# A change to a kernel

A Trainium2 kernel in raw Bass. Each change is traced through the code before it is run; then its result is given, and at the end why.

## The inputs

From the reference program:

~~~python
kernel_name = 'mk_conv_attn_hybrid_d2_conv_nchw512_r2_e1adaa'
~~~

The reference program's inputs, by name, type and shape:

~~~text
x: float32 [4, 256, 32, 32]
L0_conv_wk: float32 [128, 256]
L0_conv_bk: float32 [128]
L0_conv_wv: float32 [128, 256]
L0_conv_bv: float32 [128]
L0_conv_wq: float32 [128, 256]
L0_conv_bq: float32 [128]
L0_conv_wwg: float32 [128, 128]
L0_conv_bn1_g: float32 [128]
L0_conv_bn1_b: float32 [128]
L0_conv_bn1_m: float32 [128]
L0_conv_bn1_v: float32 [128]
L0_conv_wout: float32 [256, 128]
L0_conv_bout: float32 [256]
L0_conv_bn2_g: float32 [256]
L0_conv_bn2_b: float32 [256]
L0_conv_bn2_m: float32 [256]
L0_conv_bn2_v: float32 [256]
L1_attn_w_qkv: float32 [256, 768]
L1_attn_w_out: float32 [256, 256]
L1_attn_b_out: float32 [256]
L1_ffn_Wr: float32 [256, 8]
L1_ffn_W1: float32 [8, 256, 1024]
L1_ffn_b1: float32 [8, 1024]
L1_ffn_W2: float32 [8, 1024, 256]
L1_ffn_b2: float32 [8, 256]
~~~

## The kernel

This version passes the check below. Parts that the changes do not touch are left out, as marked.

~~~python
from contextlib import ExitStack
import concourse.bass as bass
from concourse import mybir
F32 = mybir.dt.float32
F16 = mybir.dt.float16
I32 = mybir.dt.int32
ALU = mybir.AluOpType
ACT = mybir.ActivationFunctionType
X_AXIS = mybir.AxisListType.X
P = 128
B, C, N = 4, 256, 1024
CC = C // P
NT = N // P
HALF = 512
IC = 128
HEADS, D = 8, 32
GH = 4
GROUPS = HEADS // GH
QK_ROWS = 3 * D
E, HID = 8, 1024
HC = HID // P
TT = 256
TILES = (2 * B * N) // TT + E - 1
REGION = B * N + TT
TABLE = TILES + 1
LOADS = 26
WSCALE = 64.0
MSCALE = 64.0
WE = 8192
BIG = 3.0e38
EPS = 1e-5
LOAD_GROUP = 16 * 10
MAX_FROM, MAX_EACH = 4, 3
MAX_AT = [[n for n in range(32) if MAX_FROM + n // MAX_EACH == st] for st in range(16)]
FREE = 1
PLACES = ("tk_made st_res1 ln1_kept pv_made fT_made st_v st_res0 rT_kept_v listed "
          "hs_kept st_out0 st_out1 f_kept qhi_kept qlo_kept vt_kept_a vt_kept_v idx_kept "
          "nrm_kept y_kept f_out st_q0 st_q1 y_made st_y0 st_y1 "
          "")
def hybrid_block(nc, x, wk, bk, wv, bv, wq, bq, wwg, bn1_g, bn1_b, bn1_m, bn1_v, wout, bout,
                 bn2_g, bn2_b, bn2_m, bn2_v, w_qkv, w_out, b_out, wr, w1, b1, w2, b2, out):
    ctx = ExitStack()
    def sem(name):
        return ctx.enter_context(nc.semaphore(name))
    def scratch(name, shape, dt):
        return nc.dram_tensor(name, shape, dt, kind="Internal").ap()
    q_hi_d, q_lo_d = scratch("q_hi_d", (B * C, N), F16), scratch("q_lo_d", (B * C, N), F16)
    k_hi_d, k_lo_d = scratch("k_hi_d", (B * C, N), F16), scratch("k_lo_d", (B * C, N), F16)
    v_d = scratch("v_d", (B * N, C), F32)
    res0_d = scratch("res0_d", (B * N, C), F32)
    res1_d = scratch("res1_d", (B * N, C), F32)
    list_d = scratch("list_d", (E * REGION, 2 * C), F16)
    y_d = scratch("y_d", (TILES * TT, C), F32)
    last_d = scratch("last_d", (P, WE), F16)
    with ctx:
        def sb(name, shape, dt):
            return ctx.enter_context(nc.sbuf_tensor(name, shape, dt))
        WB = sb("WB", [P, E, WE], F16)
        WORK = sb("WORK", [P, 17664], F32)
        PP = [ctx.enter_context(nc.psum_tensor(f"PP{i}", [P, 2 * HALF], F32)) for i in range(4)]
        identf = sb("identf", [P, P], F32)
        ident16 = sb("ident16", [P, P], F16)
        below16 = sb("below16", [P, P], F16)
        ones16 = sb("ones16", [P, P], F16)
        onesf = sb("onesf", [P, D], F32)
        wr16 = sb("wr16", [P, CC, 2, E], F16)
        b1c = sb("b1c", [P, E, HC], F32)
        vec = sb("vec", [P, 32], F32)
        small = sb("small", [P, 8, 8], F32)
        bst = sb("bst", [P, NT, 6], F32)
        mv = sb("mv", [P, NT, 2], F32)
        nmax = sb("nmax", [P, NT], F32)
        rsum = sb("rsum", [P, NT], F32)
        rinv = sb("rinv", [P, NT], F32)
        mxp = sb("mxp", [P, 16, 2], F32)
        mx = sb("mx", [P, 2, 16], F32)
        nmr = sb("nmr", [16, P], F16)
        w8 = sb("w8", [P, E], F32)
        ebase = sb("ebase", [P, E], F32)
        pick1 = sb("pick1", [P, B * NT, E], F32)
        pick2 = sb("pick2", [P, B * NT, E], F32)
        rank = sb("rank", [P, B * NT, E], F32)
        gate1 = sb("gate1", [P, B * NT], F32)
        gate2 = sb("gate2", [P, B * NT], F32)
# ... lines 85 to 89 left out
        def word_view(a, n):
            return WORK[:, a:a + n]
        o = [0]
        def take(n):
            o[0] += n
            assert o[0] <= 17664
            return word_view(o[0] - n, n)
        X = take(2048).rearrange("p (c n) -> p c n", c=CC)
        QV = take(2048)
# ... lines 99 to 101 left out
        PA = take(3072)
        prob = [PA[:, i * N:(i + 1) * N] for i in range(3)]
        y1 = PA[:, 0:N]
        VT = PA[:, 0:2048].rearrange("p (t c) -> p t c", t=NT)
        tok = take(2048).rearrange("p (t c) -> p t c", t=NT)
        QS = take(2048)
# ... lines 108 to 124 left out
        QP = take(4096).bitcast(F16).rearrange("p (u f h n) -> p u f h n", u=2, f=2, h=GH)
        KP = take(4096).bitcast(F16).rearrange("p (u h n) -> p u h n", u=2, h=GH)
        VV = take(2048).rearrange("p (u j d) -> p u j d", u=2, j=NT)
        OS = take(2048).rearrange("p (g n) -> p g n", g=GROUPS)
        rin = take(512)
        t1 = take(2048).rearrange("p (t c) -> p t c", t=NT)
        rows = take(2048).bitcast(F16).rearrange("p (t s c) -> p t s c", t=NT, s=2)
        wo_sb = take(512).rearrange("p (c n) -> p c n", c=CC)
        LASTW = WB[:, E - 1, :]
        PR = LASTW.bitcast(F32).rearrange("p (u h n) -> p u h n", u=2, h=GH)
        ln32 = LASTW[:, 0:4096].bitcast(F32).rearrange("p (t c) -> p t c", t=NT)
        lnr = LASTW[:, 4096:8192].rearrange("p (t s n) -> p t s n", t=NT, s=4)
        o[0] = 0
        xs = [take(512).bitcast(F16).rearrange("p (a s c) -> p a s c", a=2, s=2) for _ in range(2)]
        xT = [take(512).bitcast(F16).rearrange("p (s n) -> p s n", s=4) for _ in range(2)]
        hid = [take(2048).rearrange("p (k n) -> p k n", k=HC) for _ in range(2)]
        hs = [take(2048).bitcast(F16).rearrange("p (s k n) -> p s k n", s=2, k=HC) for _ in range(2)]
        ysb = [take(512).rearrange("p (a c) -> p a c", a=2) for _ in range(2)]
        b2b = take(2048).rearrange("p (e c) -> p e c", e=E)
        zero = take(512).bitcast(F16).rearrange("p (a c) -> p a c", a=2)
        TB = take(2048)
        cnt, lists = TB[:, 0:8], TB[:, 8:16]
        incl, start = TB[:, 16:24], TB[:, 24:32]
        thr = TB[:, 32:48]
        seq, seqc = TB[:, 48:88], TB[:, 88:128]
        te, tk = TB[:, 128:168], TB[:, 168:208]
        one8 = TB[:, 208:216]
        cmp = TB[:, 256:256 + TABLE * E].rearrange("p (s e) -> p s e", s=TABLE)
        big = TB[:, 640:640 + 256].rearrange("p (t e) -> p t e", e=E)
        big2 = TB[:, 896:896 + 256].rearrange("p (t e) -> p t e", e=E)
        tile_e = TB[:, 1152:1152 + TABLE].bitcast(I32)
        tile_row = TB[:, 1192:1192 + TABLE].bitcast(I32)
        zrow = TB[:, 1232:1240].bitcast(I32)
        zrowf = TB[:, 1240:1248]
        slot = TB[:, 1248:1312].bitcast(I32).rearrange("p (k t) -> p k t", k=2)
        slotf = TB[:, 1312:1376].rearrange("p (k t) -> p k t", k=2)
        slot_now = TB[:, 1376:1392].bitcast(I32).rearrange("p (k t) -> p k t", k=2)
        o[0] = 0
        yg = [take(2048).rearrange("p (k t c) -> p k t c", k=2, t=4) for _ in range(2)]
        tf = [take(1024).rearrange("p (t c) -> p t c", t=4) for _ in range(2)]
        ob = [take(1024).rearrange("p (c n) -> p c n", c=CC) for _ in range(2)]
        def hidden_bank(k):
            return PP[k // 2 % 2][:, (k % 2) * HALF:(k % 2) * HALF + TT]
        def turned_bank(u):
            return PP[3][:, u * HALF:(u + 1) * HALF].bitcast(F16)
        S = {}
        def s(name):
            if name not in S:
                S[name] = sem(name)
            return S[name]
        for name in ("ld_w ld_x pool_const pe_prep dve_prep act_prep mv_prep "
                     "q_made v_made k_made q_kept v_kept k_kept sc_made max_kept exp_kept ks_kept "
                     "av_made y1_kept cv_made cv_kept x1_kept tk_made tk_kept_a tk_kept_v stat_kept "
                     "sd_kept ln_kept lnT_made lnT_kept_a lnT_kept_v qk_made qhi_kept qlo_kept vt_made "
                     "vt_kept_a vt_kept_v res0_kept st_res0 st_v st_q0 st_q1 "
                     "ld_stage0 ld_stage1 scaled split_hi split_lo st_last wts_split "
                     "ld_g0 ld_g1 ld_nm00 ld_nm01 ld_nm10 ld_nm11 st_made e_kept pv_made nrm_kept "
                     "c_made c_kept nm_kept nmT_made nmr_kept ld_wo ld_res0 pr_made t1_kept stat1_kept "
                     "sd1_kept ln1_kept hi_kept rows_kept rT_made rT_kept_a rT_kept_v lg_made pick_kept "
                     "gexp_kept rk_made idx_kept st_list st_res1 phase_b cnt_made table_kept zero_kept "
                     "ld_last ld_b2 st_zero ld_xs0 ld_xs1 xT_made xT_kept h_made h_kept hs_kept "
                     "y_made y_kept st_y0 st_y1 slot_kept idx_now ld_y0 ld_y1 ld_t0 ld_t1 f_kept "
                     "fT_made f_out st_out0 st_out1 kone_kept scatter_on gather_on listed").split():
            s(name)
        block = ctx.enter_context(nc.Block())
        BQ, BV, BK, G1, BB1, M1, V1, S1, BE1 = range(9)
        BO, G2, BB2, M2, V2, S2, BE2 = (10 + 2 * i for i in range(7))
        @block.sync
        def _(sp):
            for name in PLACES.split():
                sp.sem_inc(s(name), FREE)
            col = lambda a: a.rearrange("(p o) -> p o", o=1)
            n_w = 0
            for dst, src in ((wq_raw, wq), (wv_raw, wv), (wk_raw, wk),
                             (wo_raw, wout.rearrange("(c p) i -> p c i", p=P)), (wwg_raw, wwg),
                             (wqkv_sb, w_qkv.rearrange("(c p) n -> p c n", p=P)),
                             (wr_raw, wr.rearrange("(c p) e -> p c e", p=P)),
                             (bob, b_out.rearrange("(o c) -> o c", o=1).broadcast_to((P, C))),
                             (b1_raw, b1.rearrange("e (k p) -> (e k) p", p=P)),
                             (vec[:, BQ:BQ + 1], col(bq)), (vec[:, BV:BV + 1], col(bv)),
                             (vec[:, BK:BK + 1], col(bk)), (vec[:, G1:G1 + 1], col(bn1_g)),
                             (vec[:, BB1:BB1 + 1], col(bn1_b)), (vec[:, M1:M1 + 1], col(bn1_m)),
                             (vec[:, V1:V1 + 1], col(bn1_v)),
                             *((vec[:, at + c:at + c + 1], col(src[c * P:(c + 1) * P]))
                               for at, src in ((BO, bout), (G2, bn2_g), (BB2, bn2_b), (M2, bn2_m), (V2, bn2_v))
                               for c in range(CC))):
                sp.dma_start(dst, src).then_inc(s("ld_w"), 16)
                n_w += 1
            assert n_w == LOADS
            xv = x.rearrange("b (c p) h w -> b p c (h w)", p=P)
            qk_d = ((q_hi_d, q_lo_d), (k_hi_d, k_lo_d))
            with sp.Fori(0, B) as b:
                sp.wait_ge(s("tk_made"), FREE + b * 2)
                sp.dma_start(X, xv[bass.ds(b, 1)].rearrange("o p c n -> p (o c) n")).then_inc(s("ld_x"), 16)
                sp.wait_ge(s("res0_kept"), b + 1)
                sp.dma_start(res0_d[bass.ds(b * N, N), :].rearrange("(t p) c -> p t c", p=P), tok)\
                  .then_inc(s("st_res0"), 16)
                for u in range(4):
                    sp.wait_ge(s("qlo_kept"), FREE + b * 4 + (u + 1))
                    for k in range(2):
                        dst = qk_d[u // 2][k][bass.ds(b * C + (u % 2) * P, P), :]
                        sp.dma_start(dst, qs[:, u % 2, k, :]).then_inc(s(f"st_q{u % 2}"), 16)
                sp.wait_ge(s("vt_kept_a"), FREE + b + 1)
                sp.wait_ge(s("vt_kept_v"), FREE + b + 1)
                sp.dma_start(v_d[bass.ds(b * N, N), :].rearrange("(t p) c -> p t c", p=P), VT)\
                  .then_inc(s("st_v"), 16)
            sp.wait_ge(s("st_res0"), FREE + 16 * B)
            sp.wait_ge(s("st_q0"), FREE + 64 * B)
            sp.wait_ge(s("st_q1"), FREE + 64 * B)
            sp.wait_ge(s("st_v"), FREE + 16 * B)
            sp.wait_ge(s("vt_made"), 2 * B)
            sp.wait_ge(s("split_lo"), 32)
            sp.dma_start(wo_sb, w_out.rearrange("(c p) n -> p c n", p=P)).then_inc(s("ld_wo"), 16)
            def load_group(b, g, par):
                ld = s(f"ld_g{par}")
                row = b * C + g * P
                for r, src in enumerate((q_hi_d, q_hi_d, q_lo_d)):
                    part = src[bass.ds(row, P), :].rearrange("(h d) (f n) -> d h f n", d=D, f=2)
                    for f in range(2):
                        sp.dma_start(QP[r * D:(r + 1) * D, par, f], part[:, :, f, :]).then_inc(ld, 16)
                for r, src in enumerate((k_hi_d, k_lo_d, k_hi_d)):
                    part = src[bass.ds(row, P), :].rearrange("(h d) n -> d h n", d=D)
                    sp.dma_start(KP[r * D:(r + 1) * D, par], part).then_inc(ld, 16)
                sp.dma_start(VV[:, par], v_d[bass.ds(b * N, N), g * P:(g + 1) * P]
                             .rearrange("(j p) d -> p j d", p=P)).then_inc(ld, 16)
            def store_max(par, f, b_next):
                sp.wait_ge(s("nmr_kept"), b_next)
                sp.dma_start(QP[QK_ROWS:QK_ROWS + 1, par, f].rearrange("o h n -> o (h n)"),
                             nmr[:, :]).then_inc(s(f"ld_nm{par}{f}"), 16)
            load_group(0, 0, 0)
            store_max(0, 0, 1)
            store_max(0, 1, 2)
            with sp.Fori(0, B) as b:
                batches, first_token = sp.snap(FREE + b), sp.snap(b * N)
                sp.wait_ge(s("st_res1"), FREE + b * 16)
                sp.wait_ge(s("ln1_kept"), batches)
                sp.dma_start(t1, res0_d[bass.ds(first_token, N), :].rearrange("(t p) c -> p t c", p=P))\
                  .then_inc(s("ld_res0"), 16)
                for g in range(GROUPS):
                    sp.wait_ge(s("pv_made"), FREE + b * 32 + g * 16)
                    if g == 0:
                        load_group(b, 1, 1)
                    else:
                        load_group((b + 1) % B, 0, 0)
                    for f in range(2):
                        store_max(1 - g, f, b * 4 + (2 * g + f + 3))
                sp.wait_ge(s("t1_kept"), b + 1)
                sp.dma_start(res1_d[bass.ds(b * N, N), :].rearrange("(t p) c -> p t c", p=P), t1)\
                  .then_inc(s("st_res1"), 16)
            sp.wait_ge(s("st_res1"), FREE + 16 * B)
            sp.wait_ge(s("st_last"), 16)
            sp.wait_ge(s("phase_b"), 1)
            sp.dma_start(LASTW, last_d[:, :]).then_inc(s("ld_last"), 16)
            sp.dma_start(b2b, b2.rearrange("(o e) c -> o e c", o=1).broadcast_to((P, E, C)))\
              .then_inc(s("ld_b2"), 16)
            sp.wait_ge(s("table_kept"), 1)
            sp.wait_ge(s("zero_kept"), 1)
            for e in range(E):
                r = sp.value_load(zrow[0:1, e:e + 1], min_val=0, max_val=E * REGION - TT)
                sp.dma_start(list_d[bass.ds(r, TT), :].rearrange("(a p) c -> p a c", p=P), zero)\
                  .then_inc(s("st_zero"), 16)
            sp.wait_ge(s("st_zero"), 16 * E)
            sp.wait_ge(s("st_list"), 16 * 2 * NT * B)
            def load_rows(t, u, n_before):
                r = sp.value_load(tile_row[0:1, t], min_val=0, max_val=E * REGION - TT)
                sp.dma_start(xs[u], list_d[bass.ds(r, TT), :].rearrange("(a p) (s c) -> p a s c", p=P, s=2))\
                  .then_inc(s(f"ld_xs{u}"), 16)
            load_rows(slice(0, 1), 0, 0)
            load_rows(slice(1, 2), 1, 0)
            with sp.Fori(0, (TILES - 1) // 2) as i:
                for u in range(2):
                    sp.wait_ge(s("xT_made"), i * 2 + (u + 1))
                    if u == 0:
                        load_rows(bass.ds(i * 2 + 2, 1), u, None)
                    else:
                        load_rows(bass.ds(i * 2 + 3, 1), u, None)
                    sp.wait_ge(s("y_kept"), FREE + i * 2 + (u + 1))
                    sp.dma_start(y_d[bass.ds(i * (2 * TT) + u * TT, TT), :]
                                 .rearrange("(a p) c -> p a c", p=P), ysb[u]).then_inc(s(f"st_y{u}"), 16)
            sp.wait_ge(s("y_kept"), FREE + TILES)
            sp.dma_start(y_d[(TILES - 1) * TT:TILES * TT, :].rearrange("(a p) c -> p a c", p=P), ysb[0])\
              .then_inc(s("st_y0"), 16)
            ov = out.rearrange("b (c p) h w -> b p c (h w)", p=P)
            with sp.Fori(0, B) as b:
                for f in range(2):
                    sp.wait_ge(s("fT_made"), FREE + b * 2)
                    sp.dma_start(tf[f], res1_d[bass.ds(b * N + f * HALF, HALF), :]
                                 .rearrange("(t p) c -> p t c", p=P)).then_inc(s(f"ld_t{f}"), 16)
                for f in range(2):
                    sp.wait_ge(s("f_out"), FREE + b * 2 + (f + 1))
                    sp.dma_start(ov[bass.ds(b, 1), :, :, f * HALF:(f + 1) * HALF]
                                 .rearrange("o p c n -> p (o c) n"), ob[f]).then_inc(s(f"st_out{f}"), 16)
# ... lines 317 to 319 left out
        def _(pool):
            def one_where(m, op, base):
                pool.affine_select(out=m[:, :], in_=m[:, :], compare_op=op, fill=1.0, base=base,
                                   pattern=[[-1, P]], channel_multiplier=1)
# ... lines 324 to 334 left out
            pool.drain()
            pool.sem_inc(s("pool_const"), 1)
            parts = []
            for e in [E - 1] + list(range(E - 1)):
# ... lines 339 to 343 left out
            def load_part(i):
                dst = stage[:, i % 2, :]
                if parts[i][2] >= 2 * CC * HID:
                    dst = dst.rearrange("p (k n) -> p k n", k=4)
                pool.dma_start(dst, parts[i][1]).then_inc(s(f"ld_stage{i % 2}"), 16)
# ... lines 349 to 364 left out
            with pool.Fori(0, B) as b:
                pool.wait_ge(s("idx_kept"), FREE + b + 1)
                pool.sem_inc(s("scatter_on"), 1)
                for t in range(NT):
                    for k in range(2):
# ... lines 370 to 372 left out
                pool.wait_ge(s("st_list"), (b + 1) * (16 * 2 * NT))
                pool.sem_inc(s("listed"), 1)
            pool.wait_ge(s("phase_b"), 1)
            pool.wait_ge(s("st_res1"), FREE + 16 * B)
            pool.wait_ge(s("st_list"), 16 * 2 * NT * B)
            for k in range(B * N // TT):
# ... lines 379 to 382 left out
            pool.drain()
            pool.sem_inc(s("zero_kept"), 1)
            pool.wait_ge(s("slot_kept"), 1)
            pool.wait_ge(s("st_y0"), FREE + 16 * ((TILES + 1) // 2))
            pool.wait_ge(s("st_y1"), FREE + 16 * (TILES // 2))
            with pool.Fori(0, B) as b:
                pool.wait_ge(s("idx_now"), b + 1)
                for f in range(2):
                    pool.wait_ge(s("f_kept"), FREE + b * 2)
                    pool.sem_inc(s("gather_on"), 1)
                    for t in range(4):
                        for k in range(2):
# ... lines 395 to 399 left out
        def _(act):
# ... lines 401 to 403 left out
            with act.Fori(0, B) as b:
                act.wait_ge(s("q_made"), b + 1)
                act.activation(q_sb, PP[0][:, :], ACT.Identity, bias=vec[:, BQ:BQ + 1]).then_inc(s("q_kept"), 1)
                act.wait_ge(s("st_v"), FREE + b * 16)
                for i in range(NT):
                    act.wait_ge(s("max_kept"), b * NT + (i + 1))
                    if i >= 3:
                        act.wait_ge(s("av_made"), b * NT + (i - 2))
                    act.activation(prob[i % 3], PP[i % 3][:, :], ACT.Exp, bias=nmax[:, i:i + 1],
                                   accum_out=rsum[:, i:i + 1]).then_inc(s("exp_kept"), 1)
                for c in range(CC):
                    act.wait_ge(s("cv_kept"), b * 2 + (c + 1))
                    act.activation(X[:, c], X[:, c], ACT.Relu, bias=vec[:, BE2 + c:BE2 + c + 1])\
                       .then_inc(s("x1_kept"), 1)
                act.wait_ge(s("tk_made"), FREE + b * 2 + 1)
                act.wait_ge(s("st_res0"), FREE + b * 16)
                act.activation(tok[:, 0:4], PP[2][:, :].rearrange("p (t c) -> p t c", t=4), ACT.Copy)\
                   .then_inc(s("tk_kept_a"), 1)
                act.wait_ge(s("stat_kept"), b + 1)
                act.activation(small[:, 2], small[:, 1], ACT.Sqrt).then_inc(s("sd_kept"), 1)
                act.wait_ge(s("lnT_made"), b * 2 + 1)
                act.activation(lnT[:, 0], PP[0][:, :], ACT.Copy).then_inc(s("lnT_kept_a"), 1)
                for u in range(4):
                    act.wait_ge(s("qk_made"), b * 4 + (u + 1))
                    if u >= 2:
                        act.wait_ge(s(f"st_q{u % 2}"), FREE + b * 64 + 32)
                    act.activation(qs[:, u % 2, 0], PP[(u + 2) % 4][:, :], ACT.Copy,
                                   scale=C ** -0.5 if u < 2 else 1.0).then_inc(s("qhi_kept"), 1)
                act.wait_ge(s("vt_made"), b * 2 + 1)
                act.activation(VT[:, 0:4], PP[2][:, :].rearrange("p (t c) -> p t c", t=4), ACT.Copy)\
                   .then_inc(s("vt_kept_a"), 1)
            with act.Fori(0, B) as b:
                act.wait_ge(s("rT_kept_v"), FREE + b)
                for g in range(GROUPS):
                    for st in range(16):
                        if st < 2:
                            act.wait_ge(s("pv_made"), FREE + b * 32 + g * 16)
                        else:
                            act.wait_ge(s("pv_made"), FREE + b * 32 + (g * 16 + st - 1))
                        for pr in range(2):
                            act.wait_ge(s("st_made"), b * 64 + (g * 32 + st * 2 + pr + 1))
                            act.activation(PR[:, st % 2, 2 * pr:2 * pr + 2], PP[pr][:, :]
                                           .rearrange("p (h n) -> p h n", h=2), ACT.Exp).then_inc(s("e_kept"), 1)
                act.wait_ge(s("stat1_kept"), b + 1)
                act.activation(small[:, 2], small[:, 1], ACT.Sqrt).then_inc(s("sd1_kept"), 1)
                act.wait_ge(s("ln1_kept"), FREE + b + 1)
                act.wait_ge(s("listed"), FREE + b)
                act.activation(rows[:, :, 0, :], ln32, ACT.Copy).then_inc(s("hi_kept"), 1)
                act.wait_ge(s("rT_made"), b * 2 + 1)
                act.activation(lnr[:, 0:4], PP[2][:, :].bitcast(F16).rearrange("p (t s n) -> p t s n", t=4, s=4),
                               ACT.Copy).then_inc(s("rT_kept_a"), 1)
                act.wait_ge(s("pick_kept"), b + 1)
                act.activation(rs[:, 2], rs[:, 2], ACT.Exp, scale=1.0 / WSCALE).then_inc(s("gexp_kept"), 1)
            act.wait_ge(s("table_kept"), 1)
            def gelus(t, u, at):
                e = act.value_load(tile_e[0:1, at], min_val=0, max_val=E - 1)
                for k in range(HC):
                    act.wait_ge(s("h_made"), t * HC + (k + 1))
                    act.activation(hid[u][:, k], hidden_bank(k), ACT.Gelu,
                                   bias=b1c[:, bass.ds(e, 1), k], scale=1.0 / WSCALE)\
                       .then_inc(s("h_kept"), 1)
            gelus(0, 0, slice(0, 1))
            with act.Fori(0, (TILES - 1) // 2) as i:
                for u in (1, 0):
                    act.wait_ge(s("hs_kept"), FREE + i * 8 + (0 if u else 4))
                    gelus(i * 2 + (1 if u else 2), u, bass.ds(i * 2 + (1 if u else 2), 1))
            with act.Fori(0, B) as b:
                for f in range(2):
                    act.wait_ge(s("fT_made"), FREE + b * 2 + (f + 1))
                    act.wait_ge(s(f"st_out{f}"), FREE + b * 16)
                    act.activation(ob[f], PP[f][:, :].rearrange("p (c n) -> p c n", c=CC), ACT.Copy)\
                       .then_inc(s("f_out"), 1)
        @block.tensor
        def _(pe):
            def product(dst, pairs, sem_name=None):
                for n, (lhsT, rhs) in enumerate(pairs):
                    mm = pe.matmul(dst, lhsT, rhs, start=(n == 0), stop=(n == len(pairs) - 1))
                if sem_name:
                    mm.then_inc(s(sem_name), 1)
            pe.wait_ge(s("pool_const"), 1)
            pe.wait_ge(s("ld_w"), 16 * LOADS)
            for c in range(CC):
                cols = slice(c * P, (c + 1) * P)
                pe.transpose(PP[0][:, c * P:(c + 1) * P], wq_raw[:, cols], identf[:, :])
                pe.transpose(PP[0][:, 256 + c * P:256 + (c + 1) * P], wv_raw[:, cols], identf[:, :])
                pe.transpose(PP[0][:, 512 + c * P:512 + (c + 1) * P], wo_raw[:, c], identf[:, :])
            pe.transpose(PP[0][:, 896:896 + E * HC], b1_raw, identf[0:E * HC, 0:E * HC])
            pe.transpose(PP[0][:, 768:896], wwg_raw, identf[:, :]).then_inc(s("pe_prep"), 1)
            pe.wait_ge(s("dve_prep"), 1)
            for c in range(CC):
                product(PP[1][:, c * P:(c + 1) * P], [(wk_raw[:, c * P:(c + 1) * P], wwgT)])
            product(PP[1][:, 512:640], [(bkr, wwgT)], "pe_prep")
            pe.wait_ge(s("dve_prep"), 2)
            with pe.Fori(0, B) as b:
                def halves(dst, w, src, sem_name):
                    for h in range(2):
                        n = slice(h * HALF, (h + 1) * HALF)
                        product(dst[:, n], [(w(c), src[:, c, n]) for c in range(CC)],
                                sem_name if h else None)
# ... lines 503 to 512 left out
                def scores(i):
                    if i == 0:
                        pe.wait_ge(s("q_kept"), b + 1)
                        pe.wait_ge(s("v_kept"), b + 1)
                    elif i == 2:
                        pe.wait_ge(s("k_kept"), b + 1)
                    elif i >= 3:
                        pe.wait_ge(s("exp_kept"), b * NT + (i - 2))
                    for h in range(2):
                        product(PP[i % 3][:, h * HALF:(h + 1) * HALF],
                                [(v_sb[:, i * P:(i + 1) * P], q_sb[:, h * HALF:(h + 1) * HALF])],
                                "sc_made" if h else None)
                def weigh(i):
                    pe.wait_ge(s("exp_kept"), b * NT + (i + 1))
                    pe.wait_ge(s("ks_kept"), b * NT + (i + 1))
                    if i == 0:
                        pe.wait_ge(s("vt_kept_v"), FREE + b)
                    for h in range(2):
                        mm = pe.matmul(PP[3][:, h * HALF:(h + 1) * HALF], kTs[:, i % 3],
                                       prob[i % 3][:, h * HALF:(h + 1) * HALF],
                                       start=(i == 0), stop=(i == NT - 1))
                    mm.then_inc(s("av_made"), 1)
# ... lines 535 to 545 left out
                for t in range(NT):
# ... lines 547 to 551 left out
                    if t % 4 == 3:
                        mm.then_inc(s("tk_made"), 1)
                for c in range(CC):
                    for t in range(NT):
# ... lines 556 to 569 left out
            def max_pair(n, par, base):
                f, h, i = n // 16, n // 4 % 4, n % 4
                for k in range(2):
                    at = 2 * n + k
                    if not isinstance(base, int) or at >= 2:
                        pe.wait_ge(s("c_kept"), base + (at - 1))
                    mm = pe.matmul(PP[3][:, k * HALF:(k + 1) * HALF],
                                   QP[0:QK_ROWS, par, f, h, i * P:(i + 1) * P],
                                   KP[0:QK_ROWS, par, h, k * HALF:(k + 1) * HALF], start=True, stop=True)
                    mm.then_inc(s("c_made"), 1)
            def max_row(f, n_half):
                pe.wait_ge(s("nm_kept"), n_half)
                pe.transpose(PP[3][0:16, 0:P], mx[:, f], identf[:, :]).then_inc(s("nmT_made"), 1)
            pe.wait_ge(s("ld_g0"), LOAD_GROUP)
            for n in range(32):
                if n == 16:
                    max_row(0, 1)
                    pe.wait_ge(s("nmr_kept"), 1)
                max_pair(n, 0, 0)
            max_row(1, 2)
            with pe.Fori(0, B) as b:
                pe.wait_ge(s("idx_kept"), FREE + b)
                for g in range(GROUPS):
                    def weigh_heads(st):
                        f, j = st // 8, st % 8
                        pe.wait_ge(s("e_kept"), b * 64 + (g * 32 + st * 2 + 2))
                        if j == 0:
                            pe.wait_ge(s("nrm_kept"), FREE + b * 4 + (g * 2 + f))
                        for h in range(GH):
                            pe.matmul(PP[2][h * D:(h + 1) * D, 0:HALF], VV[:, g, j, h * D:(h + 1) * D],
                                      PR[:, st % 2, h], start=(j == 0), stop=(j == 7))
                        for h in range(GH):
                            mm = pe.matmul(PP[2][h * D:(h + 1) * D, HALF:2 * HALF], onesf[:, :],
                                           PR[:, st % 2, h], start=(j == 0), stop=(j == 7))
                        mm.then_inc(s("pv_made"), 1)
                    for st in range(16):
                        f, j = st // 8, st % 8
# ... lines 607 to 621 left out
                        for n in MAX_AT[st]:
                            if n == 0:
                                pe.wait_ge(s(f"ld_g{1 - g}"), b * LOAD_GROUP + LOAD_GROUP * (g + 1))
                            if n == 16:
                                max_row(0, b * 4 + (2 * g + 3))
                                pe.wait_ge(s("nmr_kept"), b * 4 + (2 * g + 3))
                            max_pair(n, 1 - g, b * 128 + 64 * (g + 1))
                    weigh_heads(15)
                    max_row(1, b * 4 + (2 * g + 4))
                pe.wait_ge(s("nrm_kept"), FREE + b * 4 + 4)
                pe.wait_ge(s("ld_wo"), 16)
                for t in range(NT):
                    product(PP[t // 4][:, (t % 4) * C:(t % 4 + 1) * C],
                            [(OS[:, c, t * P:(t + 1) * P], wo_sb[:, c]) for c in range(CC)],
                            "pr_made" if t % 4 == 3 else None)
                pe.wait_ge(s("rows_kept"), b + 1)
                pe.wait_ge(s("nmr_kept"), b * 4 + 6)
                for t in range(NT):
                    for q in range(4):
# ... lines 641 to 645 left out
                for t in range(NT):
                    if t == 0:
                        pe.wait_ge(s("rT_kept_a"), b + 1)
                    if t == 4:
                        pe.wait_ge(s("rT_kept_v"), FREE + b + 1)
                    product(PP[0][:, t * 2 * E:(t + 1) * 2 * E],
                            [(lnr[:, t, q], wr16[:, q % 2].rearrange("p s e -> p (s e)")) for q in range(4)],
# ... lines 653 to 661 left out
            def expert(at):
                return pe.value_load(tile_e[0:1, at], min_val=0, max_val=E - 1)
            def weights(e, off, n):
                return WB[:, bass.ds(e, 1), off:off + n].rearrange("p o n -> p (o n)")
            def turn(t, u, n_load):
                pe.wait_ge(s(f"ld_xs{u}"), n_load)
                if not (isinstance(t, int) and t < 2):
                    pe.wait_ge(s("xT_kept"), t - 1)
                for q in range(4):
                    for a in range(2):
                        at = q * TT + a * P
                        mm = pe.transpose(turned_bank(u)[:, at:at + P],
                                          xs[u][:, a, q // 2, (q % 2) * P:(q % 2 + 1) * P], ident16[:, :])
                mm.then_inc(s("xT_made"), 1)
            MEET = ((0, 0), (0, 1), (1, 0))
            def first(t, u, e):
                pe.wait_ge(s("xT_kept"), t + 1)
                for k in range(HC):
                    if not (isinstance(t, int) and k < 4):
                        pe.wait_ge(s("h_kept"), t * HC + (k - 3))
                    product(hidden_bank(k),
                            [(weights(e, (w * CC + c) * HID + k * P, P), xT[u][:, d * CC + c])
                             for w, d in MEET for c in range(CC)], "h_made")
            def second(t, u, e):
                pe.wait_ge(s("hs_kept"), FREE + t * 4 + 4)
                for a in range(2):
                    product(PP[2][:, u * HALF + a * C:u * HALF + (a + 1) * C],
                            [(hs[u][:, d, k, a * P:(a + 1) * P], weights(e, 2 * CC * HID + (w * HC + k) * C, C))
                             for w, d in MEET for k in range(HC)], "y_made" if a else None)
            turn(0, 0, 16)
            first(0, 0, expert(slice(0, 1)))
            turn(1, 1, 16)
            with pe.Fori(0, (TILES - 1) // 2) as i:
# ... lines 695 to 698 left out
                turn(i * 2 + 2, 0, i * 16 + 32)
                pe.wait_ge(s("y_kept"), FREE + i * 2)
                second(i * 2, 0, e0)
                first(i * 2 + 2, 0, e2)
                turn(i * 2 + 3, 1, i * 16 + 32)
                pe.wait_ge(s("y_kept"), FREE + i * 2)
                second(i * 2 + 1, 1, e1)
            pe.wait_ge(s("y_kept"), FREE + TILES - 2)
            second(TILES - 1, 0, expert(slice(TILES - 1, TILES)))
            with pe.Fori(0, B) as b:
                for f in range(2):
                    pe.wait_ge(s("f_kept"), FREE + b * 2 + (f + 1))
                    pe.wait_ge(s("f_out"), FREE + b * 2)
                    for c in range(CC):
                        for t in range(4):
                            mm = pe.transpose(PP[f][:, c * HALF + t * P:c * HALF + (t + 1) * P],
                                              tf[f][:, t, c * P:(c + 1) * P], identf[:, :])
                    mm.then_inc(s("fT_made"), 1)
        @block.vector
        def _(dve):
            def per_tile(a):
                return a.unsqueeze(2).broadcast_to((P, a.shape[1], E))
            def per_expert(a, n):
                return a.unsqueeze(1).broadcast_to((P, n, E))
# ... lines 723 to 751 left out
            dve.drain()
            dve.sem_inc(s("dve_prep"), 1)
            def statistics(src, out_sem):
                for t in range(NT):
                    dve.bn_stats(bst[:, t], src[:, t])
                dve.drain()
                for t in range(NT):
                    dve.bn_aggr(mv[:, t], bst[:, t])
                dve.drain()
                dve.tensor_scalar(small[:, 1], mv[:, :, 1], EPS, None, ALU.add).then_inc(s(out_sem), 1)
            with dve.Fori(0, B) as b:
# ... lines 763 to 768 left out
                def scale_keys(i):
                    dve.wait_ge(s("exp_kept"), b * NT + (i + 1))
                    dve.reciprocal(rinv[:, i:i + 1], rsum[:, i:i + 1])
                    dve.drain()
                    if i >= 3:
                        dve.wait_ge(s("av_made"), b * NT + (i - 2))
                    dve.tensor_scalar(kTs[:, i % 3], kT[:, i * P:(i + 1) * P], rinv[:, i:i + 1], None,
                                      ALU.mult).then_inc(s("ks_kept"), 1)
# ... lines 777 to 788 left out
                for c in range(CC):
                    dve.wait_ge(s("cv_made"), b * 2 + (c + 1))
                    dve.scalar_tensor_tensor(out=X[:, c], in0=PP[c][:, :], scalar=vec[:, S2 + c:S2 + c + 1],
                                             in1=X[:, c], op0=ALU.mult, op1=ALU.add).then_inc(s("cv_kept"), 1)
                dve.wait_ge(s("tk_made"), FREE + b * 2 + 2)
                dve.wait_ge(s("st_res0"), FREE + b * 16)
                dve.tensor_copy(tok[:, 4:8], PP[3][:, :].rearrange("p (t c) -> p t c", t=4))\
                   .then_inc(s("tk_kept_v"), 1)
# ... lines 797 to 801 left out
                dve.drain()
                dve.wait_ge(s("st_q0"), FREE + b * 64)
                dve.wait_ge(s("st_q1"), FREE + b * 64)
                for t in range(NT):
                    dve.tensor_scalar(ln[:, t], tok[:, t], mv[:, t, 0:1], small[:, 3, t:t + 1],
# ... lines 807 to 818 left out
                dve.tensor_copy(VT[:, 4:8], PP[3][:, :].rearrange("p (t c) -> p t c", t=4))\
                   .then_inc(s("vt_kept_v"), 1)
            for name, n in (("st_v", 16), ("st_q0", 64), ("st_q1", 64), ("st_res0", 16)):
                dve.wait_ge(s(name), FREE + n * B)
            dve.memset(KP[QK_ROWS:QK_ROWS + 1], MSCALE).then_inc(s("kone_kept"), 1)
            def reduce_pair(n, base):
                for k in range(2):
                    dve.wait_ge(s("c_made"), base + (2 * n + k + 1))
                    dve.tensor_reduce(mxp[:, n % 16, k:k + 1], PP[3][:, k * HALF:(k + 1) * HALF], X_AXIS,
                                      ALU.max).then_inc(s("c_kept"), 1)
            def join_halves(f, sem_row, n_row, n_half):
                dve.drain()
                dve.tensor_reduce(mx[:, f], mxp[:, :, :], X_AXIS, ALU.max, negate=True)
                dve.drain()
                dve.tensor_scalar(mx[:, f], mx[:, f], 1.0 / MSCALE, None, ALU.mult).then_inc(s("nm_kept"), 1)
                dve.wait_ge(s("nmT_made"), n_half)
                if sem_row:
                    dve.wait_ge(s(sem_row), n_row)
                dve.tensor_copy(nmr[:, :], PP[3][0:16, 0:P]).then_inc(s("nmr_kept"), 1)
            for n in range(32):
                reduce_pair(n, 0)
                if n == 15:
                    join_halves(0, None, 0, 1)
            join_halves(1, "ld_nm00", 16, 2)
            with dve.Fori(0, B) as b:
                for g in range(GROUPS):
                    def normalise(f):
                        dve.wait_ge(s("pv_made"), FREE + b * 32 + (g * 16 + 8 * f + 8))
                        dve.reciprocal(rin, PP[2][:, HALF:2 * HALF])
                        dve.drain()
                        dve.tensor_tensor(OS[:, g, f * HALF:(f + 1) * HALF], PP[2][:, 0:HALF], rin, ALU.mult)\
                           .then_inc(s("nrm_kept"), 1)
                    for st in range(16):
                        if st == 8:
                            normalise(0)
                        for n in MAX_AT[st]:
                            reduce_pair(n, b * 128 + 64 * (g + 1))
                            if n == 15:
                                join_halves(0, f"ld_nm{g}1", b * 16 + 16, b * 4 + (2 * g + 3))
                    normalise(1)
                    join_halves(1, f"ld_nm{1 - g}0", b * 16 + 16 * (g + 1), b * 4 + (2 * g + 4))
                dve.wait_ge(s("ld_res0"), b * 16 + 16)
                for h in range(2):
                    dve.wait_ge(s("pr_made"), b * 2 + (h + 1))
                    dve.tensor_tensor(t1[:, 4 * h:4 * h + 4], PP[h][:, :].rearrange("p (t c) -> p t c", t=4),
                                      t1[:, 4 * h:4 * h + 4], ALU.add)
                dve.drain()
                dve.sem_inc(s("t1_kept"), 1)
                statistics(t1, "stat1_kept")
                dve.wait_ge(s("sd1_kept"), b + 1)
                dve.reciprocal(small[:, 3], small[:, 2])
                dve.drain()
                for t in range(NT):
                    dve.tensor_scalar(ln32[:, t], t1[:, t], mv[:, t, 0:1], small[:, 3, t:t + 1],
                                      ALU.subtract, ALU.mult)
                dve.drain()
                dve.sem_inc(s("ln1_kept"), 1)
                dve.wait_ge(s("hi_kept"), b + 1)
                dve.tensor_tensor(rows[:, :, 1, :], ln32, rows[:, :, 0, :], ALU.subtract)\
                   .then_inc(s("rows_kept"), 1)
                dve.wait_ge(s("rT_made"), b * 2 + 2)
                dve.tensor_copy(lnr[:, 4:8], PP[3][:, :].bitcast(F16).rearrange("p (t s n) -> p t s n", t=4, s=4))\
                   .then_inc(s("rT_kept_v"), 1)
                logit, oh1, oh2, val, rest, rk, tmp = [rt[:, i] for i in range(7)]
                dve.wait_ge(s("lg_made"), b + 1)
                dve.tensor_copy(tmp, PP[0][:, 0:NT * 2 * E].rearrange("p (t s e) -> p t s e", t=NT, s=2)[:, :, 1])
                dve.drain()
                dve.tensor_tensor(logit, PP[0][:, 0:NT * 2 * E]
                                  .rearrange("p (t s e) -> p t s e", t=NT, s=2)[:, :, 0], tmp, ALU.add)
                dve.drain()
                def largest(src, top, one_hot):
                    dve.tensor_reduce(top, src, X_AXIS, ALU.max)
                    dve.drain()
                    dve.tensor_tensor(val, src, per_tile(top), ALU.is_equal)
                    dve.drain()
                    dve.tensor_tensor(val, val, per_expert(w8[:, :], NT), ALU.mult)
                    dve.drain()
                    dve.tensor_reduce(rs[:, 3], val, X_AXIS, ALU.max)
                    dve.drain()
                    dve.tensor_tensor(one_hot, per_expert(w8[:, :], NT), per_tile(rs[:, 3]), ALU.is_equal)
                    dve.drain()
                largest(logit, rs[:, 0], oh1)
                dve.scalar_tensor_tensor(out=rest, in0=oh1, scalar=-BIG, in1=logit, op0=ALU.mult, op1=ALU.add)
                dve.drain()
                largest(rest, rs[:, 1], oh2)
                dve.tensor_tensor(rs[:, 2], rs[:, 1], rs[:, 0], ALU.subtract)
                dve.tensor_tensor(pick16[:, :, :], oh1, oh2, ALU.add)
                dve.drain()
                for t in range(NT):
                    dve.tensor_tensor(cum16[:, t + 1], cum16[:, t], pick16[:, t], ALU.add)
                    dve.drain()
                dve.sem_inc(s("pick_kept"), 1)
                dve.tensor_copy(pick1[:, bass.ds(b * NT, NT), :], oh1)
                dve.tensor_copy(pick2[:, bass.ds(b * NT, NT), :], oh2)
# ... lines 913 to 931 left out
                dve.drain()
                dve.wait_ge(s("listed"), FREE + b)
                dve.tensor_copy(idx[:, :, :], rs[:, 0:2]).then_inc(s("idx_kept"), 1)
            dve.wait_ge(s("idx_kept"), FREE + B)
            dve.sem_inc(s("phase_b"), 1)
            dve.wait_ge(s("zero_kept"), 1)
            dve.wait_ge(s("cnt_made"), 1)
# ... lines 939 to 972 left out
            dve.drain()
            dve.sem_inc(s("table_kept"), 1)
            dve.tensor_scalar(start, start, float(TT), None, ALU.mult)
            dve.drain()
# ... lines 977 to 984 left out
            dve.drain()
            dve.sem_inc(s("slot_kept"), 1)
            def keep_turned(t, u):
                dve.wait_ge(s("xT_made"), t + 1)
                dve.tensor_copy(xT[u].rearrange("p s n -> p (s n)"), turned_bank(u)).then_inc(s("xT_kept"), 1)
            def split_hidden(t, u):
                for j in range(HC // 2):
                    dve.wait_ge(s("h_kept"), t * HC + (2 * j + 2))
                    k = slice(2 * j, 2 * j + 2)
                    dve.tensor_copy(hs[u][:, 0, k], hid[u][:, k])
                    dve.drain()
                    dve.tensor_tensor(hs[u][:, 1, k], hid[u][:, k], hs[u][:, 0, k], ALU.subtract)\
                       .then_inc(s("hs_kept"), 1)
            def keep_output(t, u, n_store, e):
                dve.wait_ge(s("y_made"), FREE + t + 1)
                if n_store is not None:
                    dve.wait_ge(s(f"st_y{u}"), FREE + n_store)
                dve.scalar_tensor_tensor(
                    out=ysb[u], in0=PP[2][:, u * HALF:(u + 1) * HALF].rearrange("p (a c) -> p a c", a=2),
                    scalar=1.0 / WSCALE, in1=b2b[:, bass.ds(e, 1), :].broadcast_to((P, 2, C)),
                    op0=ALU.mult, op1=ALU.add).then_inc(s("y_kept"), 1)
            def expert(at):
                return dve.value_load(tile_e[0:1, at], min_val=0, max_val=E - 1)
# ... lines 1008 to 1010 left out
            with dve.Fori(0, (TILES - 1) // 2) as i:
                e0 = expert(bass.ds(i * 2, 1))
                e1 = expert(bass.ds(i * 2 + 1, 1))
                dve.wait_ge(s("y_made"), FREE + i * 2)
                split_hidden(i * 2 + 1, 1)
                keep_turned(i * 2 + 2, 0)
                keep_output(i * 2, 0, i * 16, e0)
                dve.wait_ge(s("y_made"), FREE + i * 2 + 1)
                split_hidden(i * 2 + 2, 0)
                keep_turned(i * 2 + 3, 1)
# ... lines 1021 to 1039 left out
_INS = ["x", "L0_conv_wk", "L0_conv_bk", "L0_conv_wv", "L0_conv_bv", "L0_conv_wq", "L0_conv_bq",
# ... lines 1041 to 1044 left out
_OUTS = [((4, 256, 32, 32), "float32")]
def kernel(**inputs):
# ... lines 1047 to 1052 left out
    for name in _INS:
        a = _np.ascontiguousarray(inputs[name])
        arrays[f"in_{name}_dram"] = a
        args.append(nc.dram_tensor(f"in_{name}_dram", a.shape, _mybir.dt.from_np(a.dtype), kind="ExternalInput").ap())
    for i, (shape, dtype) in enumerate(_OUTS):
        dt = _mybir.dt.from_np(_np.dtype(dtype))
        args.append(nc.dram_tensor(f"out_{i}_dram", shape, dt, kind="ExternalOutput").ap())
# ... lines 1060 to 1063 left out
~~~

## The check

Each version is built for the chip and then run in the instruction-level simulator with its race detector on. The run must end, and the outputs must be finite and agree with the reference within bounds. A version can fail by a data race, a semaphore race, a deadlock, NaN or inf, wrong values, a read of memory that it has not written, or a refusal by the build. The simulator fills memory that was never written with NaN and refuses most reads of bytes that still belong to an earlier tile.

## Change 1, to the kernel above

~~~diff
--- before.py
+++ after.py
@@ -33,7 +33,7 @@
 MAX_FROM, MAX_EACH = 4, 3
 MAX_AT = [[n for n in range(32) if MAX_FROM + n // MAX_EACH == st] for st in range(16)]
 FREE = 1
-PLACES = ("tk_made st_res1 ln1_kept pv_made fT_made st_v st_res0 rT_kept_v listed "
+PLACES = ("tk_made st_res1 pv_made fT_made st_v st_res0 rT_kept_v listed "
           "hs_kept st_out0 st_out1 f_kept qhi_kept qlo_kept vt_kept_a vt_kept_v idx_kept "
           "nrm_kept y_kept f_out st_q0 st_q1 y_made st_y0 st_y1 "
           "")
@@ -179,7 +179,7 @@
                      "vt_kept_a vt_kept_v res0_kept st_res0 st_v st_q0 st_q1 "
                      "ld_stage0 ld_stage1 scaled split_hi split_lo st_last wts_split "
                      "ld_g0 ld_g1 ld_nm00 ld_nm01 ld_nm10 ld_nm11 st_made e_kept pv_made nrm_kept "
-                     "c_made c_kept nm_kept nmT_made nmr_kept ld_wo ld_res0 pr_made t1_kept stat1_kept "
+                     "c_made c_kept nm_kept nmT_made nmr_kept ld_wo ld_res0 pr_made stat1_kept "
                      "sd1_kept ln1_kept hi_kept rows_kept rT_made rT_kept_a rT_kept_v lg_made pick_kept "
                      "gexp_kept rk_made idx_kept st_list st_res1 phase_b cnt_made table_kept zero_kept "
                      "ld_last ld_b2 st_zero ld_xs0 ld_xs1 xT_made xT_kept h_made h_kept hs_kept "
@@ -255,10 +255,8 @@
             store_max(0, 0, 1)
             store_max(0, 1, 2)
             with sp.Fori(0, B) as b:
-                batches, first_token = sp.snap(FREE + b), sp.snap(b * N)
                 sp.wait_ge(s("st_res1"), FREE + b * 16)
-                sp.wait_ge(s("ln1_kept"), batches)
-                sp.dma_start(t1, res0_d[bass.ds(first_token, N), :].rearrange("(t p) c -> p t c", p=P))\
+                sp.dma_start(t1, res0_d[bass.ds(b * N, N), :].rearrange("(t p) c -> p t c", p=P))\
                   .then_inc(s("ld_res0"), 16)
                 for g in range(GROUPS):
                     sp.wait_ge(s("pv_made"), FREE + b * 32 + g * 16)
@@ -268,7 +266,7 @@
                         load_group((b + 1) % B, 0, 0)
                     for f in range(2):
                         store_max(1 - g, f, b * 4 + (2 * g + f + 3))
-                sp.wait_ge(s("t1_kept"), b + 1)
+                sp.wait_ge(s("ln1_kept"), b + 1)
                 sp.dma_start(res1_d[bass.ds(b * N, N), :].rearrange("(t p) c -> p t c", p=P), t1)\
                   .then_inc(s("st_res1"), 16)
             sp.wait_ge(s("st_res1"), FREE + 16 * B)
@@ -863,7 +861,6 @@
                     dve.tensor_tensor(t1[:, 4 * h:4 * h + 4], PP[h][:, :].rearrange("p (t c) -> p t c", t=4),
                                       t1[:, 4 * h:4 * h + 4], ALU.add)
                 dve.drain()
-                dve.sem_inc(s("t1_kept"), 1)
                 statistics(t1, "stat1_kept")
                 dve.wait_ge(s("sd1_kept"), b + 1)
                 dve.reciprocal(small[:, 3], small[:, 2])
~~~

### Trace

1. The hunks, in order.
   - `PLACES` loses `ln1_kept`, so SP no longer adds `FREE` = 1 to it at the start.
   - The semaphore list loses `t1_kept`.
   - The SP load of `t1` loses `sp.wait_ge(s("ln1_kept"), batches)` and the two `snap` values. Its row index becomes `b * N`.
   - The SP store of `t1` to `res1_d` now waits for `ln1_kept` at `b + 1` instead of `t1_kept`.
   - DVE loses `dve.sem_inc(s("t1_kept"), 1)`, and the `drain` before it stays.

2. Load address. `bass.ds(first_token, N)` had `first_token` = `b * N`. The new `bass.ds(b * N, N)` gives rows 0, 1024, 2048 and 3072 for b = 0..3. `res0_d` has 4096 rows, so the last trip ends at 4096. The same bytes land in `t1`, and the neighbouring store already uses this index form.

3. Does the load still wait for the readers of `t1`? Trip b waits `st_res1` at `FREE + b * 16`: 1, 17, 33, 49. For b = 1, 17 means that the store of trip 0 has fully landed. The Trainium skill (DMA: Bandwidth & Descriptors) says that only the full 16 increment means all data landed. That store was issued after `ln1_kept` reached 1. DVE raises it after `dve.tensor_scalar(ln32[:, t], t1[:, t], ...)` and a `drain`, so the reads by `bn_stats` and by this op are over. The order is thus carried transitively through the store, and the removed wait is covered.

4. Does the store see the finished sum? DVE writes `t1` by `tensor_tensor(... ALU.add)`, drains, runs `statistics`, then writes `ln32`, drains, and does `dve.sem_inc(s("ln1_kept"), 1)`. The store now starts later than before, with every write to `t1` behind it. With no starting 1, `ln1_kept` is 1, 2, 3, 4 after trips 0..3, and `b + 1` matches that exactly.

5. Is `t1_kept` still used anywhere? The printed lines show one increment and one wait, both removed. The helper `s` would create a missing name anyway, so no lookup can fail on it.

6. Who else waits for `ln1_kept`? ACT does, in its second loop: `act.wait_ge(s("ln1_kept"), FREE + b + 1)`, followed by `act.wait_ge(s("listed"), FREE + b)` and the activation into `rows[:, :, 0, :]` that raises `hi_kept`. No hunk touches this line, and `FREE` is still 1.

7. The values for b = 0. Before the change, SP put 1 in `ln1_kept` and DVE made it 2, and ACT asked for 1 + 0 + 1 = 2. After it, the semaphore starts at 0 and DVE makes it 1 in trip 0. ACT still asks for 2. Can the second increment come from elsewhere? The only printed increment is the DVE one, once per trip, so it must come from DVE's trip 1.

8. Can DVE reach trip 1? Directly after the increment stands `dve.wait_ge(s("hi_kept"), b + 1)`, that is 1. `hi_kept` is raised only by the ACT activation behind the wait for 2. DVE waits for ACT, ACT waits for DVE's next trip, and the cycle closes in trip 0.

9. Is that point reached? Up to there ACT needs `e_kept` work and `stat1_kept` at 1, which DVE gives inside `statistics`. DVE needs `sd1_kept` at 1, which ACT gives before its wait. None of these depends on `ln1_kept`. PE comes to `pe.wait_ge(s("rows_kept"), b + 1)` and stays there, since `rows_kept` follows `hi_kept`.

10. The other engines. SP passes `ln1_kept` at 1 and stores `t1`, then may load trip 1 and later stop on `pv_made`. Pool waits `idx_kept` at 2 while it holds 1. Nobody can add to `ln1_kept`.

11. Does a race come before the stop? Up to trip 0's `hi_kept`, the only altered accesses are the load and the store of `t1`. Step 3 and step 4 order both. The trip 1 load writes `t1` after DVE's last trip 0 reader, so nothing unordered appears.

12. Weighing. The moved store and the shorter load condition hold. The remaining ACT wait is one too high once the starting 1 is gone, on every schedule, in the first batch of the attention loop. The forecast is a hang: ACT on `ln1_kept` at 2, DVE on `hi_kept` at 1.

Verdict before the run: it deadlocks (chance of passing: 2 in 100).

### Result

The version deadlocked.

~~~text
DeadlockException: Deadlock detected!
simulate(): machine quiescent with 8 timeline(s) still parked — deadlock:
  Core 0: DVE waits for ACT, ACT waits for DVE.
  The program has branches, so an instruction said to be still to come may never run.
  Core 0: DVE is stuck at I-5807 (TensorTensor, kernel.py:874): hi_kept (Sem170) is 0 and must be >= 1. ACT I-1481 (Activation, kernel.py:449) would add 1, but comes 1 instruction after I-1480, where ACT is stuck.
  Core 0: ACT is stuck at I-1480 (EventSemaphore, just before kernel.py:449): ln1_kept (Sem169) is 1 and must be >= 2. DVE I-5804 (Drain, just before kernel.py:874) adds 1 on each pass of its loop, and DVE is stuck in that loop at I-5807.
  Core 0: PE is stuck at I-3366 (EventSemaphore, just before kernel.py:640): rows_kept (Sem171) is 0 and must be >= 1. DVE I-5807 (TensorTensor, kernel.py:874) would add 1, but DVE is stuck at it.
  Core 0: PL is stuck at I-862 (EventSemaphore, just before kernel.py:368): idx_kept (Sem179) is 1 and must be >= 2. DVE I-5898 (TensorCopy, kernel.py:931) would add 1, but comes 72 instructions after I-5807, where DVE is stuck.
  Core 0: SP is stuck at I-243 (DMACopy, kernel.py:252): nmr_kept (Sem163) is 6 and must be >= 7. DVE I-5328 (TensorCopy, kernel.py:835) adds 1 on each pass of its loop, and DVE is stuck in that loop at I-5807; 3 more instructions would add to it.
~~~

## Trying a fix

Step 7 found it: with the starting 1 gone, the message's `ln1_kept` of 1 against ACT's 2 is the leftover `FREE` in that wait, and `hi_kept` at 0 against DVE's 1 follows. The wait has to ask for `b + 1`.

~~~diff
--- before.py
+++ after.py
@@ -445,5 +445,5 @@
                 act.wait_ge(s("stat1_kept"), b + 1)
                 act.activation(small[:, 2], small[:, 1], ACT.Sqrt).then_inc(s("sd1_kept"), 1)
-                act.wait_ge(s("ln1_kept"), FREE + b + 1)
+                act.wait_ge(s("ln1_kept"), b + 1)
                 act.wait_ge(s("listed"), FREE + b)
                 act.activation(rows[:, :, 0, :], ln32, ACT.Copy).then_inc(s("hi_kept"), 1)
~~~

ACT now asks for 1, 2, 3, 4, exactly what DVE supplies after each trip's `ln32` and drain, so `hi_kept` can rise. SP's moved store uses the same counts, and both printed waits now agree. The reload of `t1` stays ordered through `st_res1`. The remaining risk is a use of either semaphore in a left-out line, or an ordering fault in the moved store that the deadlock hid; both look unlikely. Chance of passing: 95 in 100.

The patched version passed the check.

The run confirms that all four trips complete with ACT's wait at `b + 1`, together with SP's moved store and shorter load condition; it was not run on a chip. No run tested those SP hunks alone. The patch cures the fault: the wait still stands behind the `ln32` writes and their drain. It gives up no part of the change, and the printed lines show no other wait to mend.

## Why change 1 failed

The code decides it by one rule: a threshold must not exceed the starting value plus the increments that can come before the wait has to end. Before the change, the entry in `PLACES` supplied the `FREE` that ACT's line adds. A chip would be harmed too: the Trainium skill (Debugging Trainium Hangs) lists unsatisfiable semaphore waits as a cause of hangs. Not run on a chip.

The trace in hindsight. The forecast of a deadlock was right and for the right cause; steps 6 to 8 decided it.

Step 10 is false where it says SP may "later stop on `pv_made`". In trip 1 with g = 0 that wait asks for 1 + 32 = 33, and trip 0 supplies 1 + 32 = 33, so SP passes it. SP stops in `store_max`, whose target there is 1 * 4 + 0 + 0 + 3 = 7, while `nmr_kept` is 6.

The patched version keeps the moved `t1` store and the shorter load condition and passes, which agrees with steps 3 and 4.

To carry over. When a semaphore's starting count changes, list every wait on it, on all engines, and recompute each threshold against that count and the increments that can come before the wait has to end, including waits that the diff leaves untouched.
